# A change to a kernel

A Trainium2 kernel in Tile for eight cores. Each change is traced through the code before it is run; then its result is given, and at the end why.

## The inputs

From the reference program:

~~~python
kernel_name = 'mk_pixart_seq_d2_seqx_r8_ae5c6a'
~~~

The reference program's inputs, by name, type and shape, before any split over the cores:

~~~text
x: bfloat16 [4, 512, 128]
cond_1024: bfloat16 [4, 128]
ctx_1024: bfloat16 [4, 77, 128]
L0_xcond_ln_gamma: bfloat16 [128]
L0_xcond_ln_beta: bfloat16 [128]
L0_xcond_Wq: bfloat16 [128, 128]
L0_xcond_Wk: bfloat16 [128, 128]
L0_xcond_Wv: bfloat16 [128, 128]
L0_xcond_router_W: bfloat16 [384, 3]
L0_xcond_router_b: bfloat16 [3]
L0_xcond_e_w1: bfloat16 [3, 384, 256]
L0_xcond_e_b1: bfloat16 [3, 256]
L0_xcond_e_w2: bfloat16 [3, 256, 128]
L0_xcond_e_b2: bfloat16 [3, 128]
L0_xcond_gate_w1: bfloat16 [384, 128]
L0_xcond_gate_b1: bfloat16 [128]
L0_xcond_gate_w2: bfloat16 [128, 128]
L0_xcond_gate_b2: bfloat16 [128]
L0_xcond_out_w: bfloat16 [128, 128]
L0_xcond_out_b: bfloat16 [128]
L1_xcond_W_mod: bfloat16 [128, 768]
L1_xcond_b_mod: bfloat16 [768]
L1_xcond_W_qkv: bfloat16 [128, 384]
L1_xcond_b_qkv: bfloat16 [384]
L1_xcond_W_proj: bfloat16 [128, 128]
L1_xcond_b_proj: bfloat16 [128]
L1_xcond_W_qc: bfloat16 [128, 128]
L1_xcond_b_qc: bfloat16 [128]
L1_xcond_W_kvc: bfloat16 [128, 256]
L1_xcond_b_kvc: bfloat16 [256]
L1_xcond_W_cproj: bfloat16 [128, 128]
L1_xcond_b_cproj: bfloat16 [128]
L1_xcond_W_mlp1: bfloat16 [128, 512]
L1_xcond_b_mlp1: bfloat16 [512]
L1_xcond_W_mlp2: bfloat16 [512, 128]
L1_xcond_b_mlp2: bfloat16 [128]
~~~

## The kernel

This version passes the check below.

~~~python
import concourse.tile as tile
import concourse.bass as bass
from concourse import mybir
from concourse.libnrt import (
    PhysicalAddress,
    get_dma_mask_from_physical,
    logical_to_physical_core_id,
)
FP = mybir.dt.float32
BF = mybir.dt.bfloat16
A = mybir.ActivationFunctionType
O = mybir.AluOpType
X = mybir.AxisListType.X
XY = mybir.AxisListType.XY
ENG = mybir.EngineType
EPS_HI = 9.98377799987793e-07
EPS_LO = 1e-6 - EPS_HI
_B3 = ("core_a", "core_b")
SET_EXP = "natural_log_exp_and_others"
SET_SILU = "silu_and_others"
SET_GELU = "gelu_apprx_tanh_and_others"
def input_shard_spec():
    return {
        "x": (_B3, "hbm", None),
        "cond_1024": (_B3, None),
        "ctx_1024": (_B3, None, None),
    }
def _phys(arm, r):
    return logical_to_physical_core_id(
        arm.logical - arm.logical % 8 + r, arm.node_id_4, trn_type="TRN2"
    )
def _mask(a, b):
    return get_dma_mask_from_physical(a, b) & 0xFFFF
def kernel(tc, ins, outs):
    nc = tc.nc
    out = outs[0]
    P0 = "L0_xcond_"
    P1 = "L1_xcond_"
    NS = mybir.DependencyInfo(mybir.DependencyClass.NoSync, mybir.DependencyReason.DATA)
    from contextlib import ExitStack
    with ExitStack() as es:
        sb = es.enter_context(tc.sbuf_pool(name="sb", bufs=1))
        def T(name, shape, dt=BF):
            return sb.tile(shape, dt, name=name, tag=name)
        V, S, G, PE = nc.vector, nc.scalar, nc.gpsimd, nc.tensor
        sy = nc.sync
        set_table = S.preload_act_table_set
        act = S.activation
        def mm(o, l, r, start=True, stop=True, chk=False):
            return PE.matmul(o, lhsT=l, rhs=r, start=start, stop=stop, skip_group_check=chk)
        xn_par = T("xn_par", [128, 256])
        gat = T("gat", [128, 8, 2, 128])
        cc = es.enter_context(
            tc.collective(replica_groups=[list(range(8))], shared_outs=[xn_par[:], gat[:]], sems=3)
        )
        def load(eng, name, shape, src):
            t = T(name, shape)
            eng.dma_start(out=t[:], in_=src)
            return t
        def col(name):
            return ins[name].rearrange("(p o) -> p o", o=1)
        def row(name):
            return ins[name].rearrange("(o p) -> o p", o=1)
        x_sb = load(sy, "x_sb", [128, 2, 128], ins["x"][0].rearrange("(p t) f -> p t f", t=2))
        ctx = load(sy, "ctx", [77, 128], ins["ctx_1024"][0])
        gb = T("gb", [128, 2])
        sy.dma_start(out=gb[:, 0:1], in_=col(P0 + "ln_gamma"))
        sy.dma_start(out=gb[:, 1:2], in_=col(P0 + "ln_beta"))
        wk = load(sy, "wk", [128, 128], ins[P0 + "Wk"][:, :])
        wq = load(sy, "wq", [128, 128], ins[P0 + "Wq"][:, :])
        wv = load(sy, "wv", [128, 128], ins[P0 + "Wv"][:, :])
        w1 = [T("w1_%d" % k, [128, 3, 256]) for k in range(3)]
        def load_w1(k):
            sy.dma_start(out=w1[k][:], in_=ins[P0 + "e_w1"][:, k * 128 : k * 128 + 128, :].rearrange("e p r -> p e r"))
        load_w1(1)
        rw = load(sy, "rw", [128, 3, 3], ins[P0 + "router_W"].rearrange("(k p) e -> p k e", p=128))
        load_w1(2)
        load_w1(0)
        gw1 = load(sy, "gw1", [128, 3, 128], ins[P0 + "gate_w1"].rearrange("(k p) f -> p k f", p=128))
        w2 = T("w2", [128, 3, 2, 128])
        sy.dma_start(
            out=w2[:].rearrange("p e k h -> p e (k h)"),
            in_=ins[P0 + "e_w2"].rearrange("e (p k) h -> p e (k h)", k=2),
        )
        wmod = load(sy, "wmod", [128, 768], ins[P1 + "W_mod"][:, :])
        gw2 = load(sy, "gw2", [128, 128], ins[P0 + "gate_w2"][:, :])
        ow = load(sy, "ow", [128, 128], ins[P0 + "out_w"][:, :])
        wqkv = load(sy, "wqkv", [128, 384], ins[P1 + "W_qkv"][:, :])
        wproj = load(sy, "wproj", [128, 128], ins[P1 + "W_proj"][:, :])
        wcp = load(sy, "wcp", [128, 128], ins[P1 + "W_cproj"][:, :])
        wkvc = load(sy, "wkvc", [128, 256], ins[P1 + "W_kvc"][:, :])
        wqc = load(sy, "wqc", [128, 128], ins[P1 + "W_qc"][:, :])
        wm1 = load(sy, "wm1", [128, 512], ins[P1 + "W_mlp1"][:, :])
        wm2 = load(sy, "wm2", [128, 4, 128], ins[P1 + "W_mlp2"].rearrange("(p k) f -> p k f", k=4))
        es.enter_context(tc.manual_schedule(engines={ENG.PE, ENG.Activation, ENG.DVE, ENG.Pool}))
        set_table(SET_EXP)
        ones = T("ones", [128, 256])
        V.memset(ones[:], 1.0)
        ident = T("ident", [128, 128])
        G.affine_select(
            out=ident[:], in_=ones[:, :128], pattern=[[-1, 128]],
            compare_op=O.is_equal, fill=0.0, base=0, channel_multiplier=1,
        )
        eps5 = T("eps5", [128, 1], FP)
        V.memset(eps5[:], 1e-5)
        eps6 = T("eps6", [128, 1], FP)
        V.memset(eps6[:], 1e-6)
        vte = T("vte", [128, 78])
        V.memset(vte[:, 0:1], 0.0)
        cond_e = T("cond_e", [128, 78])
        V.memset(cond_e[:], 0.0)
        br2 = T("br2", [128, 384])
        V.memset(br2[:], 0.0)
        pn = T("pn", [128, 2, 79])
        V.memset(pn[:, :, 0:1], 1.0)
        V.memset(pn[:, :, 78:79], 1.0)
        onesm = T("onesm", [128, 128])
        V.memset(onesm[:], 1.0 / 128.0)
        ebase = T("ebase", [128, 6], FP)
        V.memset(ebase[:], 2.718281828459045)
        e0r = T("e0r", [128, 128])
        V.memset(e0r[:], 0.0)
        V.memset(e0r[0:1, :], 1.0)
        onez = T("onez", [128, 4, 32])
        V.memset(onez[:], 0.0)
        for j in range(4):
            V.memset(onez[:, j, 8 * j : 8 * j + 8], 1.0)
        cnd_b = T("cnd_b", [128, 1])
        G.dma_start(out=cnd_b[:], in_=ins["cond_1024"].rearrange("o p -> p o"))
        vw = T("vw", [79, 899])
        G.dma_start(out=vw[78:79, 768:771], in_=row(P0 + "router_b"))
        G.dma_start(out=vw[78:79, 0:768], in_=ins[P0 + "e_b1"].rearrange("(o e) r -> o (e r)", o=1))
        G.dma_start(out=vw[78:79, 771:899], in_=row(P0 + "gate_b1"))
        G.dma_start(out=br2[0:1, :], in_=ins[P0 + "e_b2"].rearrange("(o e) r -> o (e r)", o=1))
        brow = T("brow", [11, 128])
        brow2 = T("brow2", [6, 128])
        def bias_rows(t, lst):
            pos = 0
            for nm_, k in lst:
                G.dma_start(out=t[pos : pos + k, :], in_=ins[nm_].rearrange("(k p) -> k p", k=k))
                pos += k
        bias_rows(brow, ((P0 + "gate_b2", 1), (P0 + "out_b", 1), (P1 + "b_mod", 6), (P1 + "b_qkv", 3)))
        pp = es.enter_context(tc.psum_pool(name="pp", bufs=1))
        def pre(name, shape, dt=FP):
            return pp.tile(shape, dt, name=name, tag="pre", bufs=1)
        with tc.psum_pool(name="ps1", bufs=1) as ps:
            def cp(name, shape, dt=FP):
                return ps.tile(shape, dt, name=name, tag="c", bufs=2)
            def hp(name, shape, dt=FP):
                return ps.tile(shape, dt, name=name, tag="h", bufs=4)
            dum = ps.tile([128, 512], FP, name="dum", tag="dum", bufs=1)
            def dummyw(n):
                for _ in range(n):
                    mm(dum[:], ones[:, 0:128], ones[:].rearrange("p (o f) -> p o f", o=1).to_broadcast([128, 2, 256]),
                       True, True, True)
            def dum256(n):
                for _ in range(n):
                    mm(dum[:, 0:256], onesm[:], ones[:], True, True, True)
            dummyw(7)
            st = T("st", [128, 2, 6], FP)
            mv = T("mv", [128, 2, 2], FP)
            rs0 = T("rs0", [128, 2], FP)
            xh = T("xh", [128, 2, 128])
            for t in range(2):
                V.bn_stats(st[:, t, :], x_sb[:, t, :])
            for t in range(2):
                V.bn_aggr(mv[:, t, :], st[:, t, :])
            act(rs0[:], mv[:, :, 1], A.Ln, bias=eps5[:, 0:1])
            act(rs0[:], rs0[:], A.Exp, scale=-0.5)
            cst = T("cst", [128, 6], FP)
            cmv = T("cmv", [128, 2], FP)
            crs = T("crs", [128, 1], FP)
            chx = T("chx", [128, 128])
            V.bn_stats(cst[:77], ctx[:])
            V.bn_aggr(cmv[:77], cst[:77])
            epst = T("epst", [128, 256])
            V.memset(epst[:], 0.0)
            V.memset(epst[0:1, :], EPS_HI)
            V.memset(epst[32:33, :], EPS_LO)
            p_ct = pre("p_ct", [128, 77], BF)
            PE.transpose(p_ct[:, :], ctx[:, :], ident[:77, :77])
            ctxT = T("ctxT", [128, 77])
            S.copy(ctxT[:], p_ct[:])
            for t in range(2):
                V.tensor_scalar(
                    xh[:, t, :], x_sb[:, t, :], mv[:, t, 0:1], rs0[:, t : t + 1], O.subtract, O.mult
                )
            p_k = hp("p_k", [128, 77])
            mm(p_k[:], wk[:], ctxT[:])
            p_nx = [cp("p_nx%d" % t, [128, 128], BF) for t in range(2)]
            PE.transpose(p_nx[0][:], xh[:, 0, :], ident[:])
            p_wq = hp("p_wq", [128, 128], BF)
            PE.transpose(p_wq[:], wq[:], ident[:])
            PE.transpose(p_nx[1][:], xh[:, 1, :], ident[:])
            kT0 = T("kT0", [128, 77])
            S.copy(kT0[:], p_k[:])
            wqT = T("wqT", [128, 128])
            S.copy(wqT[:], p_wq[:])
            cv = T("cv", [128, 3], FP)
            V.tensor_copy(cv[:, 0:2], gb[:])
            gam, bet, cnd = cv[:, 0:1], cv[:, 1:2], cv[:, 2:3]
            nxT = T("nxT", [128, 256])
            for t in range(2):
                V.tensor_scalar(nxT[:, t * 128 : t * 128 + 128], p_nx[t][:], gam, bet, O.mult, O.add)
            p_kq = hp("p_kq", [128, 77])
            mm(p_kq[:], wqT[:], kT0[:])
            p_vt = hp("p_vt", [128, 77])
            mm(p_vt[:], wv[:], ctxT[:])
            kq = T("kq", [128, 77])
            S.mul(kq[:], p_kq[:], 128.0 ** -0.5)
            act(crs[:77], cmv[:77, 1:2], A.Ln, bias=eps6[:77, 0:1])
            act(crs[:77], crs[:77], A.Exp, scale=-0.5)
            V.tensor_copy(vte[:, 1:78], p_vt[:])
            cen = T("cen", [128, 128])
            V.tensor_scalar(cen[:], ident[:], -1.0 / 128.0, None, O.add)
            p_sc = cp("p_sc", [128, 2, 128])
            for t in range(2):
                mm(p_sc[:, t, 0:77], nxT[:, t * 128 : t * 128 + 128], kq[:])
            nm = T("nm", [128, 2], FP)
            V.tensor_reduce(nm[:], p_sc[:, :, 0:77], axis=X, op=O.max, negate=True)
            V.tensor_copy(cond_e[:, 0:1], cnd_b[:])
            V.tensor_copy(cv[:, 2:3], cnd_b[:])
            sc = T("sc", [128, 1])
            sct = T("sct", [128, 2], FP)
            V.tensor_scalar(sct[:, 0:1], cnd, -80.0, None, O.max)
            pe_ = T("pe_", [128, 2, 77])
            dn = T("dn", [128, 2], FP)
            rd = T("rd", [128, 2], FP)
            for t in range(2):
                act(pe_[:, t, :], p_sc[:, t, 0:77], A.Exp, bias=nm[:, t : t + 1], accum_out=dn[:, t : t + 1])
            act(sct[:, 1:2], sct[:, 0:1], A.Exp, scale=-1.0)
            pvA = hp("pvA", [128, 512])
            pvB = hp("pvB", [128, 512])
            def vwmm(s_, k, st_):
                mm(pvA[:78, 0:512], s_[:], w1[k][:, 0:2, :].rearrange("p e r -> p (e r)"), st_, not st_, True)
                mm(pvB[:78, 0:256], s_[:], w1[k][:, 2, :], st_, not st_, True)
                mm(pvB[:78, 256:259], s_[:], rw[:, k, :], False, not st_, True)
            vwmm(vte, 1, True)
            vwmm(cond_e, 2, False)
            for t in range(2):
                V.reciprocal(rd[:, t : t + 1], dn[:, t : t + 1])
                V.tensor_scalar(pn[:, t, 1:78], pe_[:, t, :], rd[:, t : t + 1], None, O.mult)
            S.copy(vw[0:78, 512:771], pvB[:78, 0:259])
            set_table(SET_SILU)
            p_pt = cp("p_pt", [128, 256], BF)
            PE.transpose(p_pt[:79, 0:128], pn[:, 0, :], ident[:])
            V.tensor_copy(vw[0:78, 0:512], pvA[:78, :])
            pnT = T("pnT", [79, 256])
            w1v = w1[0][:].rearrange("p e (q two) -> p e two q", two=2)
            vwv = vw[:, 0:768].rearrange("p (e q two) -> p e two q", e=3, two=2)
            hT = {}
            def nx_part(e):
                hT[e] = hp("hT%d" % e, [128, 512])
                for k in range(2 if e < 3 else 1):
                    mm(hT[e][:, k * 256 : k * 256 + 256], w1v[:, e, k, :] if e < 3 else gw1[:, 0, :], nxT[:],
                       k == 0, False, True)
            def pn_part(e):
                for k in range(2 if e < 3 else 1):
                    mm(hT[e][:, k * 256 : k * 256 + 256], vwv[:, e, k, :] if e < 3 else vw[:, 771:899], pnT[:],
                       False, True, True)
            p_lg = cp("p_lg", [128, 2, 4])
            nx_part(2)
            PE.transpose(p_pt[:79, 128:256], pn[:, 1, :], ident[:])
            V.tensor_copy(pnT[:], p_pt[:79, :])
            for t in range(2):
                mm(p_lg[:, t, 0:3], nxT[:, t * 128 : t * 128 + 128], rw[:, 0, :], t == 0, False, True)
            nx_part(0)
            for t in range(2):
                mm(p_lg[:, t, 0:3], pnT[:, t * 128 : t * 128 + 128], vw[:, 768:771], False, True, True)
            pn_part(2)
            pn_part(0)
            pvC = cp("pvC", [128, 128])
            mm(pvC[:78, :], vte[:], gw1[:, 1, :], True, False)
            mm(pvC[:78, :], cond_e[:], gw1[:, 2, :], False, True)
            nx_part(1)
            pn_part(1)
            nx_part(3)
            rm = T("rm", [128, 2, 1], FP)
            V.tensor_reduce(rm[:].rearrange("p a b -> p (a b)"), p_lg[:, :, 0:3], axis=X, op=O.max, negate=True)
            rz = T("rz", [128, 2, 3], FP)
            V.tensor_tensor(rz[:], p_lg[:, :, 0:3], rm[:].to_broadcast([128, 2, 3]), O.add)
            rp = T("rp", [128, 2, 3], FP)
            G.tensor_tensor(rp[:], ebase[:].rearrange("p (a b) -> p a b", a=2), rz[:], O.pow)
            V.tensor_copy(vw[0:78, 771:899], pvC[:78, :])
            pn_part(3)
            V.tensor_scalar(sct[:, 1:2], sct[:, 1:2], 1.0, None, O.add)
            V.reciprocal(sct[:, 0:1], sct[:, 1:2])
            V.tensor_tensor(sc[:], cnd, sct[:, 0:1], O.mult)
            V.tensor_scalar(chx[:77], ctx[:], cmv[:77, 0:1], crs[:77], O.subtract, O.mult)
            p_wp = pre("p_wp", [128, 256], BF)
            PE.transpose(p_wp[:, 0:128], wproj[:], ident[:])
            PE.transpose(p_wp[:, 128:256], wcp[:], ident[:])
            wpT = T("wpT", [128, 2, 128])
            V.tensor_copy(wpT[:].rearrange("p a b -> p (a b)"), p_wp[:])
            p_cn = pre("p_cn", [128, 77], BF)
            PE.transpose(p_cn[:], chx[:77, :], ident[:77, :77])
            cnT = T("cnT", [128, 77])
            V.tensor_copy(cnT[:], p_cn[:])
            mask = T("mask", [128, 4], FP)
            V.tensor_reduce(
                mask[:], ident[:].rearrange("p (i j d) -> p j i d", i=4, j=4), axis=XY, op=O.add
            )
            hS = T("hS", [128, 4, 512])
            for e in (2, 0, 1):
                act(hS[:, e, :], hT[e][:], A.Silu)
            act(hS[:, 3, 0:256], hT[3][:, 0:256], A.Silu)
            oe = [hp("oe%d" % t, [128, 384]) for t in range(2)]
            for t in range(2):
                mm(oe[t][:], e0r[:], br2[:], True, False, True)
            for e in (2, 0, 1):
                for t in range(2):
                    for k in range(2):
                        mm(oe[t][:, e * 128 : e * 128 + 128], hS[:, e, k * 256 + t * 128 : k * 256 + t * 128 + 128],
                           w2[:, e, k, :], False, e == 1 and k == 1, True)
                if e == 2:
                    p_xT = cp("p_xT", [128, 256], BF)
                    for t in range(2):
                        PE.transpose(p_xT[:, t * 128 : t * 128 + 128], x_sb[:, t, :], ident[:])
                    dummyw(1)
                elif e == 0:
                    dummyw(1)
            p_g = hp("p_g", [128, 256])
            mm(p_g[:], gw2[:], hS[:, 3, 0:256])
            p_bc = pre("p_bc", [128, 16], BF)
            PE.transpose(p_bc[:, 0:11], brow[:, :], ident[:11, :11])
            oeS = [T("oeS%d" % t, [128, 384]) for t in range(2)]
            xT = T("xT", [128, 256])
            dg = T("dg", [128, 6, 128])
            def mkdg(t, e):
                V.tensor_scalar(dg[:, t * 3 + e, :], ident[:], rp[:, t, e : e + 1], 0.5, O.mult, O.mult)
            rsum = T("rsum", [128, 2], FP)
            V.tensor_reduce(rsum[:], rp[:], axis=X, op=O.add)
            rr = T("rr", [128, 2], FP)
            mkdg(0, 0)
            V.reciprocal(rr[:], rsum[:])
            for t in range(2):
                act(oeS[t][:], oe[t][:], A.Copy, scale=rr[:, t : t + 1])
            mkdg(0, 1)
            mkdg(0, 2)
            for e in range(3):
                mkdg(1, e)
            V.tensor_copy(xT[:], p_xT[:])
            bc = T("bc", [128, 16], FP)
            V.tensor_copy(bc[:, 0:11], p_bc[:, 0:11])
            hb = T("hb", [128, 2], FP)
            V.tensor_scalar(hb[:], bc[:, 0:2], 0.5, None, O.mult)
            p_mod = pre("p_mod", [128, 8])
            for j in range(6):
                mm(p_mod[:, j : j + 1], wmod[:, j * 128 : j * 128 + 128], sc[:], j == 0, True, True)
            dum256(2)
            p_r = cp("p_r", [128, 256])
            for t in range(2):
                for e in range(3):
                    mm(p_r[:, t * 128 : t * 128 + 128], oeS[t][:, e * 128 : e * 128 + 128],
                       dg[:, t * 3 + e, :], t == 0 and e == 0, e == 2, True)
            tg = T("tg", [128, 256], FP)
            act(tg[:], p_g[:], A.Tanh, scale=0.5, bias=hb[:, 0:1])
            set_table(SET_EXP)
            rS = T("rS", [128, 256])
            V.tensor_copy(rS[:], p_r[:])
            p_xc1 = cp("p_xc1", [128, 256])
            mm(p_xc1[:], cen[:], xT[:], True, False)
            dum256(1)
            p_r2 = hp("p_r2", [128, 256])
            mm(p_r2[:], ow[:], rS[:])
            tg1 = T("tg1", [128, 256], FP)
            V.tensor_scalar(tg1[:], tg[:], 1.0, None, O.add)
            y0 = T("y0", [128, 256])
            V.scalar_tensor_tensor(y0[:], p_r2[:], hb[:, 1:2], tg1[:], O.add, O.mult)
            mm(p_xc1[:], cen[:], y0[:], False, True)
            def ln_feat(name, xc, alloc, fill):
                pv = alloc(name + "_pv", [128, 256])
                mm(pv[:, 0:256], ones[:, 0:128], epst[:], True, False)
                sq = T(name + "_sq", [128, 256])
                S.square(sq[:], xc)
                fill(1)
                mm(pv[:, 0:256], onesm[:], sq[:], False, True)
                fill(4)
                rs = T(name + "_rs", [128, 256], FP)
                act(pv[:, 0:256], pv[:, 0:256], A.Ln)
                act(rs[:], pv[:, 0:256], A.Exp, scale=-0.5)
                xn = T(name + "_xn", [128, 256])
                return xn, rs
            xn1, rs1 = ln_feat("l1", p_xc1[:], cp, dum256)
            mod = T("mod", [128, 6], FP)
            V.tensor_tensor(mod[:], p_mod[:, 0:6], bc[:, 2:8], O.add)
            s1 = T("s1", [128, 2], FP)
            V.tensor_scalar(s1[:, 0:1], mod[:, 1:2], 1.0, None, O.add)
            V.tensor_scalar(s1[:, 1:2], mod[:, 4:5], 1.0, None, O.add)
            modb = T("modb", [128, 6])
            V.tensor_copy(modb[:], mod[:])
            gate_a = mod[:, 2:3]
            ceng = T("ceng", [128, 128])
            V.tensor_scalar(ceng[:], cen[:], gate_a, None, O.mult)
            wqkvm = T("wqkvm", [128, 384])
            V.tensor_scalar(wqkvm[:], wqkv[:], s1[:, 0:1], None, O.mult)
            p_b = pre("p_b", [128, 8])
            mm(p_b[:, 0:1], wqkv[:, 0:128], modb[:, 0:1], True, True, True)
            mm(p_b[:, 1:2], wqkv[:, 256:384], modb[:, 0:1], False, True, True)
            p_wpc = pre("p_wpc", [128, 256])
            mm(p_wpc[:, 0:128], wpT[:, 0, :], ceng[:], True, True, True)
            mm(p_wpc[:, 128:256], wpT[:, 1, :], cen[:], False, True, True)
            dum256(2)
            bcol = T("bcol", [128, 2], FP)
            V.tensor_tensor(bcol[:, 0:1], p_b[:, 0:1], bc[:, 8:9], O.add)
            V.tensor_tensor(bcol[:, 1:2], p_b[:, 1:2], bc[:, 10:11], O.add)
            bqm = T("bqm", [128, 4], FP)
            V.tensor_scalar(bqm[:], mask[:], bcol[:, 0:1], None, O.mult)
            wpC = T("wpC", [128, 2, 128])
            V.tensor_copy(wpC[:].rearrange("p a b -> p (a b)"), p_wpc[:])
            V.tensor_tensor(xn1[:], p_xc1[:], rs1[:], O.mult)
            vz = T("vz", [128, 4, 4, 4, 32])
            vcz = T("vcz", [128, 4, 4, 32])
            for c in range(2):
                G.memset(vz[:, c].rearrange("p b c d -> p (b c d)"), 0.0)
            bias_rows(brow2, ((P1 + "b_qc", 1), (P1 + "b_kvc", 2), (P1 + "b_proj", 1), (P1 + "b_cproj", 1),
                              (P1 + "b_mlp2", 1)))
            bm1 = T("bm1", [1, 512])
            G.dma_start(out=bm1[:], in_=row(P1 + "b_mlp1"))
            for arm in tc.SwitchCoreId([ENG.Pool], n=512):
                me = arm.logical % 8
                pd = _phys(arm, me ^ 1)
                cc.remote_dma(
                    xn_par[:], xn1[:], remote_sem=cc.sems[0], pid=PhysicalAddress.from_phys(pd).pnc,
                    routing_id=arm.pa.rid, dma_engine_mask=_mask(arm.pa.phys, pd),
                )
            for c in range(2, 4):
                G.memset(vz[:, c].rearrange("p b c d -> p (b c d)"), 0.0)
            G.memset(vcz[:].rearrange("p b c d -> p (b c d)"), 0.0)
            cc.wait_inc(cc.sems[0], 16, acquire=[xn_par[:]])
        ps = es.enter_context(tc.psum_pool(name="ps2", bufs=1, reuse_waits="tile"))
        def big(name, shape, dt=FP):
            return ps.tile(shape, dt, name=name, tag="big", bufs=3)
        xb = pre
        def accb(name, shape, dt=FP):
            return ps.tile(shape, dt, name=name, tag="acc", bufs=1)
        def vz_dst(tl, n, off):
            a = tl[:]
            return bass.AP(tensor=a.tensor, offset=a.offset + off,
                           ap=[[a.ap[0][0], n], [128, 4], [40, 4], [1, 8]])
        class Qm:
            def __init__(self, name, bcolv, bm, a, b):
                self.t, self.bcolv, self.bm, self.a, self.b = T(name, [128, 4, 256]), bcolv, bm, a, b
            def dve(self, j):
                V.tensor_scalar(self.t[:, j, :], self.a[:, 0:256], self.bcolv, mask[:, j : j + 1], O.add, O.mult)
            def act(self, j):
                S.activation(self.t[:, j, :], self.b[:, 0:256], A.Identity, scale=mask[:, j : j + 1],
                             bias=self.bm[:, j : j + 1])
        kT = [T("kT%d" % c, [128, 128]) for c in range(4)]
        def k_out(c, src):
            V.tensor_copy(kT[c][:], src)
        def v_out(c, src):
            V.tensor_copy(vz_dst(vz, 128, c * 512), src.rearrange("p (i j d) -> p i j d", i=4, j=4))
        pk0 = big("pk0", [128, 256])
        pqa = big("pqa", [128, 256])
        pqb = accb("pqb", [128, 256])
        pv0 = xb("pv0", [128, 256])
        qm = Qm("qm", bcol[:, 0:1], bqm, pqa, pqb)
        mm(pk0[:], wqkvm[:, 128:256], xn1[:])
        mm(pqa[:], wqkvm[:, 0:128], xn1[:])
        mm(pqb[:], wqkvm[:, 0:128], xn1[:])
        for c in range(2):
            mm(pv0[:, c * 128 : c * 128 + 128], xn1[:, c * 128 : c * 128 + 128], wqkvm[:, 256:384],
               c == 0, True, True)
        S.copy(kT[0][:], pk0[:, 0:128])
        qm.dve(0)
        qm.act(1)
        qm.dve(2)
        qm.dve(3)
        for c in range(2):
            v_out(c, pv0[:, c * 128 : c * 128 + 128])
        k_out(1, pk0[:, 128:256])
        class Attn:
            def __init__(self, name, q, kt, chunks, vsel, nk):
                self.name, self.q, self.kt, self.vsel, self.nk = name, q, kt, vsel, nk
                self.units = [(c, jp) for c in chunks for jp in range(2)]
                self.nu = len(self.units)
                self.p, self.first = {}, set()
            def S(self, u):
                c, jp = self.units[u]
                nk = self.nk
                st = [big("%s_s%d%d" % (self.name, u, h), [128, 2, 512]) for h in range(2)]
                for i in (2, 3, 0, 1):
                    mm(st[i // 2][:nk, i % 2, :], self.kt[c][32 * i : 32 * i + 32, 0:nk],
                       self.q[32 * i : 32 * i + 32, 2 * jp : 2 * jp + 2, :].rearrange("p a b -> p (a b)"))
                for h in range(2):
                    p_ = sb.tile([128, 2, 2, 256], BF, name=self.name + "p", tag="prob", bufs=5)
                    if u == self.nu - 1 and h == 1:
                        for jj in range(2):
                            act(p_[:nk, :, jj, :], st[h][:nk, :, jj * 256 : jj * 256 + 256], A.Exp, scale=8.0 ** -0.5)
                    else:
                        act(p_[:nk].rearrange("p a b c -> p (a b c)"),
                            st[h][:nk].rearrange("p a b -> p (a b)"), A.Exp, scale=8.0 ** -0.5)
                    for i in (2 * h, 2 * h + 1):
                        for jj in range(2):
                            self.p[u, i, jj] = p_[:nk, i % 2, jj, :]
            def PV(self, u):
                c, jp = self.units[u]
                last = u == self.nu - 1
                for g in ((0, 1), (2, 3)) if last else ((0, 1, 2, 3),):
                    for jj in range(2):
                        j = jp * 2 + jj
                        for w in range(2):
                            for i in g:
                                l = self.vsel(c, i, j) if w == 0 else onez[: self.nk, j, :]
                                st_ = i not in self.first
                                self.first.add(i)
                                mm(self.acc[32 * i : 32 * i + 32, w * 256 : w * 256 + 256], l,
                                   self.p[u, i, jj], st_, last and jj == 1 and w == 1, True)
            def run(self, hooks=()):
                hooks = list(hooks)
                self.S(0)
                self.acc = accb(self.name + "acc", [128, 512])
                for u in range(self.nu):
                    if u + 1 < self.nu:
                        self.S(u + 1)
                    if hooks:
                        hooks.pop(0)()
                    self.PV(u)
                return self.acc
        def normalize(name, acc):
            r = T(name + "_rd", [128, 256], FP)
            act(acc[:, 256:512], acc[:, 256:512], A.Ln)
            act(r[:], acc[:, 256:512], A.Exp, scale=-1.0)
            o = T(name + "_o", [128, 256])
            V.tensor_tensor(o[:], acc[:, 0:256], r[:], O.mult)
            return o
        L = {}
        def h_par():
            pkv = xb("pkv", [128, 512])
            mm(pkv[:, 0:256], wqkvm[:, 128:256], xn_par[:], True, True, True)
            for c in range(2):
                mm(pkv[:, 256 + c * 128 : 384 + c * 128], xn_par[:, c * 128 : c * 128 + 128], wqkvm[:, 256:384],
                   False, True, True)
            for k in range(2):
                k_out(2 + k, pkv[:, k * 128 : k * 128 + 128])
            for k in range(2):
                v_out(2 + k, pkv[:, 256 + k * 128 : 384 + k * 128])
        def h_bias():
            p_bc2 = pre("p_bc2", [128, 8], BF)
            PE.transpose(p_bc2[:, 0:6], brow2[:, :], ident[:6, :6])
            L["bd"] = bd = T("bd", [128, 8], FP)
            V.tensor_copy(bd[:, 0:6], p_bc2[:, 0:6])
            bcolb = T("bcolb", [128, 2])
            V.tensor_copy(bcolb[:, 0:1], bcol[:, 1:2])
            V.tensor_copy(bcolb[:, 1:2], bd[:, 2:3])
            p_b2 = pre("p_b2", [128, 8])
            mm(p_b2[:, 0:1], wproj[:], bcolb[:, 0:1], True, True, True)
            mm(p_b2[:, 1:2], wcp[:], bcolb[:, 1:2], False, True, True)
            L["bqcm"] = bqcm = T("bqcm", [128, 4], FP)
            V.tensor_scalar(bqcm[:], mask[:], bd[:, 0:1], None, O.mult)
            L["bc2"] = bc2 = T("bc2", [128, 3], FP)
            V.tensor_tensor(bc2[:, 0:2], p_b2[:, 0:2], bd[:, 3:5], O.add)
            V.tensor_tensor(bc2[:, 0:1], bc2[:, 0:1], gate_a, O.mult)
            V.tensor_tensor(bc2[:, 2:3], mod[:, 5:6], bd[:, 5:6], O.mult)
            L["x1p"] = x1p = T("x1p", [128, 256])
            V.scalar_tensor_tensor(x1p[:], y0[:], bc2[:, 0:1], xT[:], O.add, O.add)
            L["x1pp"] = x1pp = T("x1pp", [128, 256])
            V.tensor_scalar(x1pp[:], x1p[:], bc2[:, 1:2], None, O.add)
        def h_cross2():
            p_kc = pre("p_kc", [128, 208])
            mm(p_kc[:, 0:77], wkvc[:, 0:128], cnT[:], True, True, True)
            mm(p_kc[:77, 80:208], cnT[:], wkvc[:, 128:256], False, True, True)
            L["kcT"] = kcT = T("kcT", [128, 77])
            V.tensor_copy(kcT[:], p_kc[:, 0:77])
            V.tensor_copy(vz_dst(vcz, 77, 0), p_kc[:77, 80:208].rearrange("p (i j d) -> p i j d", i=4, j=4))
        def h_mlp():
            L["wm1m"] = wm1m = T("wm1m", [128, 512])
            V.tensor_scalar(wm1m[:], wm1[:], s1[:, 1:2], None, O.mult)
            p_br = pre("p_br", [128, 512])
            mm(p_br[0:1, :], modb[:, 3:4], wm1[:], True, False)
            mm(p_br[0:1, :], ones[0:1, 0:1], bm1[:], False, True)
            L["b1r"] = b1r = T("b1r", [1, 512])
            V.tensor_copy(b1r[:], p_br[0:1, :])
        def h_mlp2():
            gmd = T("gmd", [128, 128])
            V.tensor_scalar(gmd[:], ident[:], mod[:, 5:6], None, O.mult)
            p_gm = pre("p_gm", [128, 128])
            mm(p_gm[:], ones[:, 0:128], gmd[:])
            gm = T("gm", [128, 1, 128])
            V.tensor_copy(gm[:, 0, :], p_gm[:])
            L["w2g"] = w2g = T("w2g", [128, 4, 128])
            V.tensor_tensor(w2g[:], wm2[:], gm[:].to_broadcast([128, 4, 128]), O.mult)
            L["p_xc2"] = p_xc2 = xb("p_xc2", [128, 256])
            mm(p_xc2[:], cen[:], L["x1p"][:], True, False)
        sa = Attn("sa", qm.t, kT, [0, 1, 2, 3], lambda c, i, j: vz[:, c, i, j, :], 128)
        acc = sa.run([h_par, h_bias, h_mlp, h_cross2, h_mlp2])
        x1p, x1pp, kcT, wm1m, b1r, w2g, bd, bc2 = (
            L[k] for k in ("x1p", "x1pp", "kcT", "wm1m", "b1r", "w2g", "bd", "bc2"))
        D = {}
        def fill2(n):
            for _ in range(n):
                mm(D["t"][:, 0:256], onesm[:], ones[:], True, True, True)
        D["t"] = big("dum2", [128, 512])
        fill2(4)
        oT = normalize("sa", acc)
        p_xc2 = L["p_xc2"]
        mm(p_xc2[:], wpC[:, 0, :], oT[:], False, True)
        xn2, rs2 = ln_feat("l2", p_xc2[:], big, fill2)
        V.tensor_tensor(xn2[:], p_xc2[:], rs2[:], O.mult)
        q2 = Qm("qm2", bd[:, 0:1], L["bqcm"], big("pq2a", [128, 256]), big("pq2b", [128, 256]))
        mm(q2.a[:], wqc[:], xn2[:])
        mm(q2.b[:], wqc[:], xn2[:])
        p_pj = accb("p_pj", [128, 256])
        mm(p_pj[:], wproj[:], oT[:])
        q2.act(1)
        q2.dve(0)
        q2.dve(2)
        q2.dve(3)
        x2 = T("x2", [128, 256])
        V.scalar_tensor_tensor(x2[:], p_pj[:], gate_a, x1pp[:], O.mult, O.add)
        ca = Attn("ca", q2.t, [kcT], [0], lambda c, i, j: vcz[:77, i, j, :], 77)
        p_xc3 = xb("p_xc3", [128, 256])
        def h_x2():
            mm(p_xc3[:], cen[:], x2[:], True, False)
        D["t"] = accb("dum4", [128, 512])
        fill2(4)
        acc2 = ca.run([h_x2])
        D["t"] = big("dum3", [128, 512])
        fill2(4)
        o2T = normalize("ca", acc2)
        mm(p_xc3[:], wpC[:, 1, :], o2T[:], False, True)
        xn3, rs3 = ln_feat("l3", p_xc3[:], big, fill2)
        set_table(SET_GELU)
        V.tensor_tensor(xn3[:], p_xc3[:], rs3[:], O.mult)
        p_cj = big("p_cj", [128, 256])
        mm(p_cj[:], wcp[:], o2T[:])
        x3 = T("x3", [128, 256])
        V.scalar_tensor_tensor(x3[:], p_cj[:], bc2[:, 2:3], x2[:], O.add, O.add)
        hm = [big("hm%d" % t, [128, 4, 128]) for t in range(2)]
        wm1v = wm1m[:].rearrange("p (q k) -> p k q", k=4)
        b1v = b1r[:].rearrange("p (q k) -> p k q", k=4)
        p_y = [big("p_y0", [128, 128]), accb("p_y1", [128, 128])]
        for t in range(2):
            for k in range(4):
                mm(hm[t][:, k, :], b1v[:, k, :], ones[0:1, 0:128], k == 0, False, True)
        for t in range(2):
            for k in range(4):
                mm(hm[t][:, k, :], wm1v[:, k, :], xn3[:, t * 128 : t * 128 + 128], False, True, True)
        for t in range(2):
            mm(p_y[t][:], x3[:, t * 128 : t * 128 + 128], ident[:], True, False)
        yo = T("yo", [128, 2, 128])
        for t in range(2):
            hg = T("hg%d" % t, [128, 4, 128])
            act(hg[:].rearrange("p a b -> p (a b)"), hm[t][:].rearrange("p a b -> p (a b)"), A.Gelu_apprx_tanh)
            for k in range(4):
                mm(p_y[t][:], hg[:, k, :], w2g[:, k, :], False, k == 3)
            V.tensor_copy(yo[:, t, :], p_y[t][:])
        ov = out.rearrange("b (h p t) f -> p (b h) t f", h=2, t=2)
        for arm in tc.SwitchCoreId([ENG.Pool, ENG.SP, ENG.Activation], n=512):
            me = arm.logical % 8
            pd = _phys(arm, 0)
            if me:
                cc.remote_dma(
                    gat[:, me], yo[:], remote_sem=cc.sems[1 if me < 4 else 2],
                    pid=PhysicalAddress.from_phys(pd).pnc,
                    routing_id=arm.pa.rid, dma_engine_mask=_mask(arm.pa.phys, pd),
                )
            else:
                def tot(rs):
                    return sum(bin(_mask(_phys(arm, r), pd)).count("1") for r in rs)
                nc.sync.dma_start(out=ov[:, 0], in_=yo[:])
                cc.wait_inc(cc.sems[1], tot(range(1, 4)), acquire=[gat[:, 1:4]])
                nc.sync.dma_start(out=ov[:, 1:4], in_=gat[:, 1:4])
                cc.wait_inc(cc.sems[2], tot(range(4, 8)), acquire=[gat[:, 4:8]])
                nc.scalar.dma_start(out=ov[:, 4:8], in_=gat[:, 4:8])
~~~

## The check

Each version is built for the chip and then run in the instruction-level simulator with its race detector on. The run must end, and the outputs must be finite and agree with the reference within bounds. A version can fail by a data race, a semaphore race, a deadlock, NaN or inf, wrong values, a read of memory that it has not written, or a refusal by the build. The simulator fills memory that was never written with NaN and refuses most reads of bytes that still belong to an earlier tile. Tile gives a tile its slot at its first write; tiles of one tag take their slots in the order in which the code first writes them, while other ready work may be reordered; a deadlock over slots is found when the kernel is built. The race detector takes semaphore waits and drains, with what follows from them, as order. Queue order serves between TensorE's matmuls and transposes, except in the row-tile case below; on another engine it does not order a compute instruction's write after an earlier compute instruction's read, whatever the distance. It also counts as data races, when nothing orders them, two engines on one PSUM bank and 32-partition quadrant, reads included; two matmuls from different row tiles of one tiling mode into one bank and quadrant; and two Pool instructions in which different Q7 cores both read or both write the same 16 partitions, the cores being counted from each operand's start partition. A wait on an engine's compute instruction covers its earlier compute instructions. Most reads of SBUF or PSUM bytes last written under another tensor's name are refused, padding included.

## Change 1, to the kernel above

~~~diff
--- before.py
+++ after.py
@@ -173,7 +173,7 @@
             chx = T("chx", [128, 128])
             V.bn_stats(cst[:77], ctx[:])
             V.bn_aggr(cmv[:77], cst[:77])
-            epst = T("epst", [128, 256])
+            epst = T("epst", [128, 1])
             V.memset(epst[:], 0.0)
             V.memset(epst[0:1, :], EPS_HI)
             V.memset(epst[32:33, :], EPS_LO)
@@ -244,7 +244,7 @@
             set_table(SET_SILU)
             p_pt = cp("p_pt", [128, 256], BF)
             PE.transpose(p_pt[:79, 0:128], pn[:, 0, :], ident[:])
-            V.tensor_copy(vw[0:78, 0:512], pvA[:78, :])
+            V.tensor_copy(vw[0:78, 0:256], pvA[:78, 0:256])
             pnT = T("pnT", [79, 256])
             w1v = w1[0][:].rearrange("p e (q two) -> p e two q", two=2)
             vwv = vw[:, 0:768].rearrange("p (e q two) -> p e two q", e=3, two=2)
@@ -262,6 +262,7 @@
             nx_part(2)
             PE.transpose(p_pt[:79, 128:256], pn[:, 1, :], ident[:])
             V.tensor_copy(pnT[:], p_pt[:79, :])
+            V.tensor_copy(vw[0:78, 256:512], pvA[:78, 256:512])
             for t in range(2):
                 mm(p_lg[:, t, 0:3], nxT[:, t * 128 : t * 128 + 128], rw[:, 0, :], t == 0, False, True)
             nx_part(0)
@@ -292,14 +293,6 @@
             PE.transpose(p_wp[:, 128:256], wcp[:], ident[:])
             wpT = T("wpT", [128, 2, 128])
             V.tensor_copy(wpT[:].rearrange("p a b -> p (a b)"), p_wp[:])
-            p_cn = pre("p_cn", [128, 77], BF)
-            PE.transpose(p_cn[:], chx[:77, :], ident[:77, :77])
-            cnT = T("cnT", [128, 77])
-            V.tensor_copy(cnT[:], p_cn[:])
-            mask = T("mask", [128, 4], FP)
-            V.tensor_reduce(
-                mask[:], ident[:].rearrange("p (i j d) -> p j i d", i=4, j=4), axis=XY, op=O.add
-            )
             hS = T("hS", [128, 4, 512])
             for e in (2, 0, 1):
                 act(hS[:, e, :], hT[e][:], A.Silu)
@@ -316,9 +309,10 @@
                     p_xT = cp("p_xT", [128, 256], BF)
                     for t in range(2):
                         PE.transpose(p_xT[:, t * 128 : t * 128 + 128], x_sb[:, t, :], ident[:])
-                    dummyw(1)
-                elif e == 0:
-                    dummyw(1)
+                    p_cn = pre("p_cn", [128, 77], BF)
+                    PE.transpose(p_cn[:], chx[:77, :], ident[:77, :77])
+                    cnT = T("cnT", [128, 77])
+                    V.tensor_copy(cnT[:], p_cn[:])
             p_g = hp("p_g", [128, 256])
             mm(p_g[:], gw2[:], hS[:, 3, 0:256])
             p_bc = pre("p_bc", [128, 16], BF)
@@ -347,7 +341,22 @@
             p_mod = pre("p_mod", [128, 8])
             for j in range(6):
                 mm(p_mod[:, j : j + 1], wmod[:, j * 128 : j * 128 + 128], sc[:], j == 0, True, True)
-            dum256(2)
+            mod = T("mod", [128, 6], FP)
+            V.tensor_tensor(mod[:], p_mod[:, 0:6], bc[:, 2:8], O.add)
+            s1 = T("s1", [128, 2], FP)
+            V.tensor_scalar(s1[:, 0:1], mod[:, 1:2], 1.0, None, O.add)
+            V.tensor_scalar(s1[:, 1:2], mod[:, 4:5], 1.0, None, O.add)
+            modb = T("modb", [128, 6])
+            V.tensor_copy(modb[:], mod[:])
+            gate_a = mod[:, 2:3]
+            ceng = T("ceng", [128, 128])
+            V.tensor_scalar(ceng[:], cen[:], gate_a, None, O.mult)
+            wqkvm = T("wqkvm", [128, 384])
+            V.tensor_scalar(wqkvm[:], wqkv[:], s1[:, 0:1], None, O.mult)
+            mask = T("mask", [128, 4], FP)
+            V.tensor_reduce(
+                mask[:], ident[:].rearrange("p (i j d) -> p j i d", i=4, j=4), axis=XY, op=O.add
+            )
             p_r = cp("p_r", [128, 256])
             for t in range(2):
                 for e in range(3):
@@ -363,14 +372,22 @@
             dum256(1)
             p_r2 = hp("p_r2", [128, 256])
             mm(p_r2[:], ow[:], rS[:])
+            p_b = pre("p_b", [128, 8])
+            mm(p_b[:, 0:1], wqkv[:, 0:128], modb[:, 0:1], True, True, True)
+            mm(p_b[:, 1:2], wqkv[:, 256:384], modb[:, 0:1], False, True, True)
             tg1 = T("tg1", [128, 256], FP)
             V.tensor_scalar(tg1[:], tg[:], 1.0, None, O.add)
             y0 = T("y0", [128, 256])
             V.scalar_tensor_tensor(y0[:], p_r2[:], hb[:, 1:2], tg1[:], O.add, O.mult)
+            bcol = T("bcol", [128, 2], FP)
+            V.tensor_tensor(bcol[:, 0:1], p_b[:, 0:1], bc[:, 8:9], O.add)
+            V.tensor_tensor(bcol[:, 1:2], p_b[:, 1:2], bc[:, 10:11], O.add)
+            bqm = T("bqm", [128, 4], FP)
+            V.tensor_scalar(bqm[:], mask[:], bcol[:, 0:1], None, O.mult)
             mm(p_xc1[:], cen[:], y0[:], False, True)
             def ln_feat(name, xc, alloc, fill):
                 pv = alloc(name + "_pv", [128, 256])
-                mm(pv[:, 0:256], ones[:, 0:128], epst[:], True, False)
+                mm(pv[:, 0:256], ones[:, 0:128], epst[:].to_broadcast([128, 256]), True, False)
                 sq = T(name + "_sq", [128, 256])
                 S.square(sq[:], xc)
                 fill(1)
@@ -382,32 +399,10 @@
                 xn = T(name + "_xn", [128, 256])
                 return xn, rs
             xn1, rs1 = ln_feat("l1", p_xc1[:], cp, dum256)
-            mod = T("mod", [128, 6], FP)
-            V.tensor_tensor(mod[:], p_mod[:, 0:6], bc[:, 2:8], O.add)
-            s1 = T("s1", [128, 2], FP)
-            V.tensor_scalar(s1[:, 0:1], mod[:, 1:2], 1.0, None, O.add)
-            V.tensor_scalar(s1[:, 1:2], mod[:, 4:5], 1.0, None, O.add)
-            modb = T("modb", [128, 6])
-            V.tensor_copy(modb[:], mod[:])
-            gate_a = mod[:, 2:3]
-            ceng = T("ceng", [128, 128])
-            V.tensor_scalar(ceng[:], cen[:], gate_a, None, O.mult)
-            wqkvm = T("wqkvm", [128, 384])
-            V.tensor_scalar(wqkvm[:], wqkv[:], s1[:, 0:1], None, O.mult)
-            p_b = pre("p_b", [128, 8])
-            mm(p_b[:, 0:1], wqkv[:, 0:128], modb[:, 0:1], True, True, True)
-            mm(p_b[:, 1:2], wqkv[:, 256:384], modb[:, 0:1], False, True, True)
             p_wpc = pre("p_wpc", [128, 256])
             mm(p_wpc[:, 0:128], wpT[:, 0, :], ceng[:], True, True, True)
             mm(p_wpc[:, 128:256], wpT[:, 1, :], cen[:], False, True, True)
             dum256(2)
-            bcol = T("bcol", [128, 2], FP)
-            V.tensor_tensor(bcol[:, 0:1], p_b[:, 0:1], bc[:, 8:9], O.add)
-            V.tensor_tensor(bcol[:, 1:2], p_b[:, 1:2], bc[:, 10:11], O.add)
-            bqm = T("bqm", [128, 4], FP)
-            V.tensor_scalar(bqm[:], mask[:], bcol[:, 0:1], None, O.mult)
-            wpC = T("wpC", [128, 2, 128])
-            V.tensor_copy(wpC[:].rearrange("p a b -> p (a b)"), p_wpc[:])
             V.tensor_tensor(xn1[:], p_xc1[:], rs1[:], O.mult)
             vz = T("vz", [128, 4, 4, 4, 32])
             vcz = T("vcz", [128, 4, 4, 32])
@@ -465,11 +460,13 @@
         S.copy(kT[0][:], pk0[:, 0:128])
         qm.dve(0)
         qm.act(1)
+        k_out(1, pk0[:, 128:256])
         qm.dve(2)
         qm.dve(3)
         for c in range(2):
             v_out(c, pv0[:, c * 128 : c * 128 + 128])
-        k_out(1, pk0[:, 128:256])
+        wpC = T("wpC", [128, 2, 128])
+        V.tensor_copy(wpC[:].rearrange("p a b -> p (a b)"), p_wpc[:])
         class Attn:
             def __init__(self, name, q, kt, chunks, vsel, nk):
                 self.name, self.q, self.kt, self.vsel, self.nk = name, q, kt, vsel, nk
@@ -564,14 +561,6 @@
             L["kcT"] = kcT = T("kcT", [128, 77])
             V.tensor_copy(kcT[:], p_kc[:, 0:77])
             V.tensor_copy(vz_dst(vcz, 77, 0), p_kc[:77, 80:208].rearrange("p (i j d) -> p i j d", i=4, j=4))
-        def h_mlp():
-            L["wm1m"] = wm1m = T("wm1m", [128, 512])
-            V.tensor_scalar(wm1m[:], wm1[:], s1[:, 1:2], None, O.mult)
-            p_br = pre("p_br", [128, 512])
-            mm(p_br[0:1, :], modb[:, 3:4], wm1[:], True, False)
-            mm(p_br[0:1, :], ones[0:1, 0:1], bm1[:], False, True)
-            L["b1r"] = b1r = T("b1r", [1, 512])
-            V.tensor_copy(b1r[:], p_br[0:1, :])
         def h_mlp2():
             gmd = T("gmd", [128, 128])
             V.tensor_scalar(gmd[:], ident[:], mod[:, 5:6], None, O.mult)
@@ -584,9 +573,9 @@
             L["p_xc2"] = p_xc2 = xb("p_xc2", [128, 256])
             mm(p_xc2[:], cen[:], L["x1p"][:], True, False)
         sa = Attn("sa", qm.t, kT, [0, 1, 2, 3], lambda c, i, j: vz[:, c, i, j, :], 128)
-        acc = sa.run([h_par, h_bias, h_mlp, h_cross2, h_mlp2])
-        x1p, x1pp, kcT, wm1m, b1r, w2g, bd, bc2 = (
-            L[k] for k in ("x1p", "x1pp", "kcT", "wm1m", "b1r", "w2g", "bd", "bc2"))
+        acc = sa.run([h_par, h_bias, h_cross2, h_mlp2])
+        x1p, x1pp, kcT, w2g, bd, bc2 = (
+            L[k] for k in ("x1p", "x1pp", "kcT", "w2g", "bd", "bc2"))
         D = {}
         def fill2(n):
             for _ in range(n):
@@ -597,11 +586,19 @@
         p_xc2 = L["p_xc2"]
         mm(p_xc2[:], wpC[:, 0, :], oT[:], False, True)
         xn2, rs2 = ln_feat("l2", p_xc2[:], big, fill2)
+        wm1m = T("wm1m", [128, 512])
+        V.tensor_scalar(wm1m[:], wm1[:], s1[:, 1:2], None, O.mult)
+        p_br = big("p_br", [128, 512])
+        mm(p_br[0:1, :], modb[:, 3:4], wm1[:], True, False)
+        mm(p_br[0:1, :], ones[0:1, 0:1], bm1[:], False, True)
+        b1r = T("b1r", [1, 512])
+        V.tensor_copy(b1r[:], p_br[0:1, :])
         V.tensor_tensor(xn2[:], p_xc2[:], rs2[:], O.mult)
-        q2 = Qm("qm2", bd[:, 0:1], L["bqcm"], big("pq2a", [128, 256]), big("pq2b", [128, 256]))
+        q2 = Qm("qm2", bd[:, 0:1], L["bqcm"], accb("pq2a", [128, 256]), big("pq2b", [128, 256]))
         mm(q2.a[:], wqc[:], xn2[:])
         mm(q2.b[:], wqc[:], xn2[:])
-        p_pj = accb("p_pj", [128, 256])
+        fill2(3)
+        p_pj = big("p_pj", [128, 256])
         mm(p_pj[:], wproj[:], oT[:])
         q2.act(1)
         q2.dve(0)
@@ -613,8 +610,6 @@
         p_xc3 = xb("p_xc3", [128, 256])
         def h_x2():
             mm(p_xc3[:], cen[:], x2[:], True, False)
-        D["t"] = accb("dum4", [128, 512])
-        fill2(4)
         acc2 = ca.run([h_x2])
         D["t"] = big("dum3", [128, 512])
         fill2(4)
~~~

### Trace

1. The diff, in order.
 - `epst` shrinks from [128, 256] to [128, 1]; its three memsets stay.
 - The copy of `pvA` into `vw` splits into columns 0:256 and 256:512, the second after the `pnT` copy.
 - `p_cn`/`cnT` (tag `pre`) move into the `e == 2` branch; `mask` moves out; two `dummyw(1)` calls go.
 - After `p_mod`: `dum256(2)` goes; `mod`, `s1`, `modb`, `gate_a`, `ceng`, `wqkvm` and `mask` arrive.
 - `p_b` (tag `pre`) moves after `p_r2`; `bcol` and `bqm` come before the second `p_xc1` matmul.
 - `ln_feat` reads `epst[:].to_broadcast([128, 256])`.
 - The old block goes, leaving `p_wpc` (tag `pre`); the `wpC` copy leaves it.
 - In the attention preamble `k_out(1, ...)` moves up, and the `wpC` copy lands after both `v_out` calls.
 - `h_mlp` goes; its work moves after `ln_feat("l2")` with `p_br` in tag `big`; the hook list has four entries.
 - `pq2a` goes to tag `acc`, `p_pj` to tag `big`; `fill2(3)` is added, `dum4` with `fill2(4)` removed.

2. `epst`. Does every row still hold a value? `V.memset(epst[:], 0.0)` covers 128 rows, then row 0 gets EPS_HI and row 32 gets EPS_LO. The broadcast moving operand is one element per partition with step 0 over 256 columns, the type stays bf16, and `dummyw` already broadcasts a moving operand. The sum over partitions is again EPS_HI + EPS_LO in every column. Closed by the full memset.

3. `vw` split. Which reader comes first? `pn_part(2)` reads `vwv[:, 2, ...]`, columns 512:768, written by `S.copy(vw[0:78, 512:771], ...)`. `pn_part(0)` reads 0:256 and `pn_part(1)` reads 256:512; both copies precede them in the code. Row 78 comes from the three Pool DMAs. `pvA` keeps its `h` slot until the second copy. The fourth hT allocation after the set p_k, p_wq, p_kq, p_vt, pvA, pvB is hT1, written after `pvC`, and the second copy sits well before that. Nothing in that copy waits on hT1, so this closes.

4. `p_cn`. It needs the single `pre` slot after `p_wp`, whose reader is the `wpT` copy, earlier on VectorE. The `cnT` copy reads `p_cn` before `p_bc` is first written, and depends only on `chx` and `ident`. The order p_wp, p_cn, p_bc, p_mod is served one at a time.

5. `mod` block. `V.tensor_tensor(mod[:], p_mod[:, 0:6], bc[:, 2:8], O.add)` follows the `bc` copy and the six `p_mod` matmuls, which read `sc`, computed earlier. It has one PSUM input and one SBUF input. `mask` is now written after `mkdg` and before `bqm`, its first reader. `cen` and `wqkv` are ready. Closed.

6. `p_b`. It takes the `pre` slot after `p_mod`, released by the `mod` add. The matmuls read `modb`. `bcol` reads `p_b` twice ahead of the second `p_xc1` matmul. Then `p_wpc` may be written, since both readers of `p_b` are earlier on VectorE. So far the chain is p_ct, p_wp, p_cn, p_bc, p_mod, p_b, p_wpc, each with its reader ahead of the next writer.

7. Next holder of `pre` after `p_wpc`. In the attention section `xb = pre`, and `pv0 = xb("pv0", [128, 256])`. `pre` is `pp.tile(shape, dt, name=name, tag="pre", bufs=1)`, and `pp` is entered on the outer stack, so leaving the `ps1` block does not free it. There is one slot. The question is whether `p_wpc` is released before `pv0` is first written.
 The only reader of `p_wpc` is `V.tensor_copy(wpC[:]..., p_wpc[:])`. Earlier that copy stood before the `xn1` multiply. Now the VectorE order is: xn1 multiply, `qm.dve(0)`, `k_out(1)`, `qm.dve(2)`, `qm.dve(3)`, `v_out(0)`, `v_out(1)`, then the `wpC` copy.
 `v_out(c, pv0[:, c * 128 : c * 128 + 128])` reads `pv0`. `pv0` is written by `mm(pv0[:, c * 128 ...], xn1..., wqkvm[:, 256:384], ...)` on TensorE.

8. By hand. Slot `pre`: held by `p_wpc` since its two matmuls. TensorE runs `pk0`, `pqa`, `pqb`, then reaches the c = 0 matmul into `pv0`, whose first write needs the slot, hence the `wpC` copy. VectorE runs through `qm.dve(3)` and reaches `v_out(0)`, which needs that `pv0` matmul. The `wpC` copy stands behind both `v_out` calls. Cycle: `pv0` matmul -> `wpC` copy -> `v_out` -> `pv0` matmul.

9. Could the `wpC` copy be hoisted? `tc.manual_schedule(engines={ENG.PE, ENG.Activation, ENG.DVE, ENG.Pool})` names the engines of both sides, so their written order is the order that runs. The Trainium skill states that VectorE's queue is strict FIFO, so nothing passes `v_out` at run time either. Could `pv0` sit elsewhere? Tag `pre` has `bufs=1`, and `pv0` names no other tag. The cycle stands, and it does not depend on data or timing.

10. The later hunks, briefly. Tag `big`, three slots: dum2, l2_pv and p_br fill them; pq2b is a fourth while dum2 lives on to `fill2(3)`. By the pq2b matmul the Exp has read l2_pv and the `b1r` copy, ahead of the `xn2` multiply, has read p_br, so two slots can be free; `p_pj` takes another. `pq2a` takes `acc` once the `oT` multiply has read the attention accumulator, and the cross-attention accumulator waits on `q2.dve`, all earlier. `modb[:, 3:4]` and `bm1` are written long before. The four hooks still serve eight units; `h_mlp2` uses `x1p`, made in `h_bias`, an earlier hook. No second fault arises here.

11. Weighing. The epsilon broadcast, the `vw` split and the `big` rotation close. The `pre` cycle is certain on every schedule and is met when slots are assigned at build time, ahead of any value or race. The forecast is a deadlock over the one `pre` slot, between `p_wpc` and `pv0`.

Verdict before the run: it deadlocks (chance of passing: 3 in 100).

### Result

The version deadlocked.

~~~text
concourse.bass_interp.DeadlockException: Deadlock detected!
Tile pv0_1002 (needed by I-1007, InstMatmult from kernel.py::50) is waiting for a slot of tag 'pre' of pool 'pp' (bufs=1); all of that tag's slots are held by p_wpc_457.
If the tiles on a line above must be live at the same time, raise bufs= for their tag or give some of them another tag.
Core 0, ins I-1008, InstMatmult from kernel.py::50 deadlocked waiting for instruction I-1007, InstMatmult from kernel.py::50 to start in instruction I-1008
Core 0, ins I-1015, InstTensorCopy from kernel.py::448 deadlocked waiting for instruction I-1008, InstMatmult from kernel.py::50 to complete in instruction I-1015
Core 0, ins I-1015, InstTensorCopy from kernel.py::448 deadlocked waiting for instruction I-1007, InstMatmult from kernel.py::50 to complete in instruction I-1015
Core 0, ins I-1016, InstTensorCopy from kernel.py::448 deadlocked waiting for instruction I-1015, InstTensorCopy from kernel.py::448 to start in instruction I-1016
Core 0, ins I-1018, InstTensorCopy from kernel.py::469 deadlocked waiting for instruction I-1016, InstTensorCopy from kernel.py::448 to start in instruction I-1018
Core 0, ins I-1021, InstMatmult from kernel.py::50 deadlocked waiting for instruction I-1008, InstMatmult from kernel.py::50 to start in instruction I-1021
Core 0, ins I-1023, InstMatmult from kernel.py::50 deadlocked waiting for instruction I-1021, InstMatm
~~~

## Trying a fix

Step 8 found this fault. The message matches it: `pv0_1002` (I-1007) waits for the one `pre` slot that `p_wpc_457` holds. I-1015 and I-1016 are the `v_out` copies, and I-1018 is likely the `wpC` copy. That copy has to precede both `v_out` calls.

~~~diff
--- before.py
+++ after.py
@@ -464,8 +464,8 @@
         qm.dve(2)
         qm.dve(3)
+        wpC = T("wpC", [128, 2, 128])
+        V.tensor_copy(wpC[:].rearrange("p a b -> p (a b)"), p_wpc[:])
         for c in range(2):
             v_out(c, pv0[:, c * 128 : c * 128 + 128])
-        wpC = T("wpC", [128, 2, 128])
-        V.tensor_copy(wpC[:].rearrange("p a b -> p (a b)"), p_wpc[:])
         class Attn:
             def __init__(self, name, q, kt, chunks, vsel, nk):
~~~

The `wpC` copy then waits only for `p_wpc` matmuls and earlier VectorE work; `qm.dve(3)` needs `pqa`, written ahead of `pv0` on TensorE. The slot is released and the cycle is gone. No tile or byte is added. The remaining risk is a fault that the deadlock hid, in the `big` and `acc` rotation or the broadcast `epst`; recounted, the slots suffice and each reader precedes the next holder. Chance of passing: 91 in 100.

The patched version passed the check.

The run confirms that moving the two `wpC` lines ahead of the `v_out` loop cures the deadlock; other hunks were not tested alone, and the patched version was not run on a chip. The `pv0` matmuls now wait for the copy behind `qm.dve(3)`. The cause's "I-1018 is likely the `wpC` copy" can be firm: counted from the diff, line 469 is that copy.

## Why change 1 failed

The deciding rule, from the code (`bufs=1`, the shared tag and the manual order) and the message, is that a tile's last reader must not stand behind work that needs the tile's successor in the slot. Before the change the `wpC` copy preceded the `xn1` multiply, ahead of both readers of `pv0`, so the same `pre` tag was harmless.

On a chip. The build stops while the instructions are being ordered, so no program exists and nothing reaches a chip.

The trace in hindsight. Steps 7 and 8 decided it and hold. Step 3 is false in a count: "The fourth hT allocation after the set p_k, p_wq, p_kq, p_vt, pvA, pvB is hT1". The order is hT2, hT0, hT1, so it is the third, the ninth tile of tag `h`; the conclusion drawn from it is unaffected. Step 9 inferred from the argument list of `tc.manual_schedule` that the written order runs; the message settles it for these copies, since I-1018 waits for I-1016 to start. The trace named no second fault, and the patched version showed none.

To carry over. When a change moves the last read of a tile later under a fixed engine order, find the tile that needs its slot (with `bufs=1`, the next of that tag) and check that no instruction now ahead of the read on its engine depends, directly or through another engine, on that tile.
